# A change to a kernel

A Trainium2 kernel in Tile. Each change is traced through the code before it is run; then its result is given, and at the end why.

## The inputs

From the reference program:

~~~python
kernel_name = 'mk_macaron_d4_jaxref_r8_8adc66'
~~~

The reference program's inputs, by name, type and shape:

~~~text
L0_attn_x: float32 [4, 512, 128]
L0_attn_w_qkv: float32 [384, 128]
L0_attn_w_out: float32 [128, 128]
L0_attn_rel_emb: float32 [129, 8]
L0_ffn_input_patterns: float32 [1024, 128]
L0_ffn_process_input_weights: float32 [512, 1024]
L0_ffn_process_values: float32 [512, 64]
L0_ffn_output_input_weights: float32 [1024, 64]
L0_ffn_output_patterns: float32 [1024, 128]
L1_attn_Wq: float32 [128, 128]
L1_attn_Wk: float32 [128, 128]
L1_attn_Wv: float32 [128, 128]
L1_attn_Wo: float32 [128, 128]
L1_attn_Wb: float32 [128, 16]
L1_attn_bb: float32 [16]
L1_ffn_in_proj_w: float32 [384, 128]
L1_ffn_in_proj_b: float32 [384]
L1_ffn_out_proj_w: float32 [128, 128]
L1_ffn_out_proj_b: float32 [128]
L1_ffn_gate_w: float32 [8, 128]
L1_ffn_gate_b: float32 [8]
L1_ffn_expert_w: float32 [8, 128, 128]
L1_ffn_expert_b: float32 [8, 128]
L1_ffn_ln1_w: float32 [128]
L1_ffn_ln1_b: float32 [128]
L1_ffn_ln2_w: float32 [128]
L1_ffn_ln2_b: float32 [128]
L2_attn_Wqkv: float32 [384, 128]
L2_attn_Wout: float32 [128, 128]
L2_ffn_router_w: float32 [128, 8]
L2_ffn_router_b: float32 [8]
L2_ffn_w1: float32 [8, 128, 1024]
L2_ffn_b1: float32 [8, 1024]
L2_ffn_w2: float32 [8, 512, 128]
L2_ffn_b2: float32 [8, 128]
L3_attn_Wq: float32 [128, 128]
L3_attn_bq: float32 [128]
L3_attn_Wk: float32 [128, 128]
L3_attn_bk: float32 [128]
L3_attn_Wv: float32 [128, 128]
L3_attn_bv: float32 [128]
L3_attn_Wo: float32 [128, 128]
L3_attn_bo: float32 [128]
L3_ffn_wqkv: float32 [2, 128, 1536]
L3_ffn_q_scale: float32 [2, 64]
L3_ffn_k_scale: float32 [2, 64]
L3_ffn_wo: float32 [2, 512, 128]
L3_ffn_ln_g: float32 [2, 128]
L3_ffn_ln_b: float32 [2, 128]
L3_ffn_w1: float32 [2, 128, 682]
L3_ffn_b1: float32 [2, 682]
L3_ffn_w2: float32 [2, 341, 128]
L3_ffn_b2: float32 [2, 128]
~~~

## The kernel

This version passes the check below. Parts that the changes do not touch are left out, as marked.

~~~python
import math
from collections import deque
from contextlib import contextmanager
import numpy as np
import concourse.bass as bass
import concourse.tile as tile
from concourse import mybir
from concourse._compat import with_exitstack
from concourse.bass import ts
from concourse.masks import make_identity
F32, I32 = mybir.dt.float32, mybir.dt.int32
AF = mybir.ActivationFunctionType
ALU = mybir.AluOpType
AX = mybir.AxisListType
P = 128
B, S, D, H, HD = 4, 512, 128, 16, 8
NT = B * S // P
# ... lines 18 to 23 left out
HCH = [(0, 128), (128, 128), (256, HID - 256)]
KI, KP, KO = 128, 64, 128
SLOTS = NT + 7
class Columns:
    def __init__(self, blocks):
        self.at, self.n = {}, 0
        for name, width in blocks:
            self.at[name] = (self.n, self.n + width)
            self.n += width
    def __call__(self, t, name):
        a, b = self.at[name]
        return t[:, a:b]
    def pack(self, parts):
        out = np.zeros((P, self.n), np.float32)
        for name, (a, b) in self.at.items():
# ... lines 39 to 47 left out
W0 = Columns([
    ("ip", 1024), ("piw", 8 * 512), ("pv", 4 * 64), ("oiw", 1024), ("op", 8 * 128),
    ("wqkv", 384), ("wo", 128), ("E", 512),
# ... lines 51 to 78 left out
def tile_macaron(ctx, tc, x_in, const_in, vec_in, w0_in, ws_in, ws3_in, w2f_in, w3_in, out):
    nc = tc.nc
    pool = lambda name, **kw: tc.tile_pool(name=name, bufs=1, **kw)
    keep = ctx.enter_context(pool("keep"))
    dram = ctx.enter_context(pool("dram", space=bass.MemoryType.DRAM))
    psum = {}
    @contextmanager
    def banks(name, **bufs):
        with pool(name, space=bass.MemoryType.PSUM) as p:
# ... lines 88 to 96 left out
    w0 = keep.tile([P, WA], F32, tag="wa", name="w0")
    for a, b in ((W0.at["ip"][0], W0.at["ip"][1]), (W0.at["piw"][0], W0.at["op"][1]), (W0.at["wqkv"][0], W0.n)):
# ... lines 99 to 113 left out
    yT = keep.tile([P, B, S], F32, name="yT")
    yTf = yT.rearrange("p b s -> p (b s)")
    last_evac = [0]
    def evac(dst, src):
        last_evac[0] ^= 1
        if last_evac[0]:
            nc.scalar.copy(dst, src)
# ... lines 121 to 126 left out
    def mm_in_order(dst, lhsT, rhs, start=True, stop=True):
        tc.keep_in_program_order(nc.tensor.matmul(dst, lhsT=lhsT, rhs=rhs, start=start, stop=stop))
# ... lines 129 to 134 left out
    def inverse_root(sb, dst, src, name, op, c, eng=None):
# ... lines 136 to 141 left out
        for i in range(3):
            to = dst if i == 2 else yy
            eng.tensor_mul(t, yy, yy)
            if eng is nc.vector:
                eng.scalar_tensor_tensor(t, t, -0.5, xx, ALU.mult, ALU.mult)
                eng.scalar_tensor_tensor(to, t, 1.5, yy, ALU.add, ALU.mult)
            else:
                eng.tensor_mul(t, t, xx)
                eng.tensor_scalar(t, t, -0.5, 1.5, ALU.mult, ALU.add)
                eng.tensor_mul(to, t, yy)
# ... lines 152 to 165 left out
    def to_yT():
        for b in range(B):
# ... lines 168 to 170 left out
            evac(yT[:, b, :], pt)
    def statistics(src, b, eng=None):
# ... lines 173 to 180 left out
    def scaled(dst, src, b, stats):
        mv, r = stats
# ... lines 183 to 185 left out
    def normalize(dst, src, b, eng=None):
        scaled(dst, src, b, statistics(src, b, eng))
    def turn(b):
# ... lines 189 to 191 left out
        nc.scalar.copy(yT[:, b, :], pt)
# ... lines 193 to 202 left out
    def tick(busy=False):
        clock[0] += 1
        for c in list(chains):
# ... lines 206 to 208 left out
    def leave_normed(b, spare, gap, eng=None):
        st = []
        spare(1, lambda: st.append(statistics(x, b, eng)), False)
        def scale():
            scaled(y, x, b, st[0])
            ready.add(b)
        spare(gap, scale, False)
        spare(gap, lambda: turn(b))
    ready = set()
    def finish_chains(b=None):
        for c in list(chains):
# ... lines 220 to 239 left out
    def project_out(sb, o, rec, wo):
        ao = sb.tile([P, D], F32, tag="ao", name="ao", bufs=2)
        if rec is None:
            nc.vector.tensor_copy(ao, o)
        else:
            nc.vector.tensor_mul(
                ao.rearrange("p (h d) -> p h d", d=HD), o.rearrange("p (h d) -> p h d", d=HD), bcast(rec, HD)
            )
        pt = bank("t", "pt_o")
        transpose(pt[:, :D], ao)
        aoT = sb.tile([P, P], F32, tag="aoT", name="aoT", bufs=2)
        nc.scalar.copy(aoT, pt[:, :D])
        po = bank("m", "po")
        mm(po[:, :D], aoT, wo)
        return po[:, :D]
    def softmax_heads(sb, s, n):
# ... lines 256 to 259 left out
        nc.scalar.activation(s, s, AF.Exp, scale=SC8)
# ... lines 261 to 282 left out
    def l0_ffn(tag):
        with pool(tag) as sb:
            begin(sb)
            acc = sb.tile([P, 8, B], F32, name="acc")
            ip = W0(w0, "ip")
            for c in range(8):
                for b in range(B):
                    pa = bank("s", "pa")
                    mm(pa, ip[:, ts(c, P)], yT[:, b, :])
                    ga = sb.tile([P, S], F32, tag="ga", name="ga", bufs=2)
                    nc.scalar.activation(ga, pa, AF.Gelu, accum_out=acc[:, c, b : b + 1])
            def top(vals, n, k, name):
                w = sb.tile([B, n], F32, tag=f"w{n}", name=f"w_{name}")
                first = None
                for i in range(k // 8):
                    m8 = sb.tile([B, 8], F32, tag=f"m8{min(i, 1)}", name="m8", bufs=2)
                    nc.vector.max(m8, vals if i == 0 else w)
                    nc.vector.match_replace(w, m8, vals if i == 0 else w, GONE)
                    first = m8 if first is None else first
                return w, first
            def masked(w, vals, n, name, **kw):
                r = sb.tile([B, n], F32, tag=f"r{n}", name=name)
                nc.vector.scalar_tensor_tensor(r, w, GONE, vals, ALU.is_equal, ALU.mult, **kw)
                return r
            def columns(row, n, name):
                pt = bank("t", "pt_c")
                for c in range(n):
                    transpose(pt[:, ts(c, B)], row[:, ts(c, P)])
                r = sb.tile([P, n, B], F32, tag="cols", name=name, bufs=2)
                nc.vector.tensor_copy(r, pt[:, : n * B].rearrange("p (n b) -> p n b", b=B))
                return r
            ra = sb.tile([B, 1024], F32, tag="ra", name="ra")
            for half in range(2):
                pt = bank("t", "pt_a")
                for c in range(4):
                    transpose(pt[:B, ts(c, P)], acc[:, half * 4 + c, :])
                nc.vector.tensor_scalar_mul(ra[:, ts(half, 512)], pt[:B, :], 1.0 / S)
            w, _ = top(ra, 1024, KI, "in")
            reprT = columns(masked(w, ra, 1024, "repr"), 8, "reprT")
            pp = bank("m", "pp")
            piw = W0(w0, "piw").rearrange("p (c n) -> p c n", n=512)
            for c in range(8):
                mm(pp[:B, :], reprT[:, c, :], piw[:, c, :], c == 0, c == 7)
            pa = sb.tile([B, 512], F32, name="pact")
            nc.scalar.activation(pa, pp[:B, :], AF.Gelu)
            w, first = top(pa, 512, KP, "proc")
            nm = sb.tile([B, 1], F32, name="nm")
            nc.vector.tensor_scalar_mul(nm, first[:, 0:1], -1.0)
            ea = sb.tile([B, 512], F32, name="ea")
            nc.scalar.activation(ea, pa, AF.Exp, bias=nm)
            sm = sb.tile([B, 1], F32, name="sm")
            pw = masked(w, ea, 512, "pw", accum_out=sm)
            nc.vector.reciprocal(sm, sm)
            nc.vector.tensor_scalar_mul(pw, pw, sm)
            pwT = columns(pw, 4, "pwT")
            pg = bank("m", "pg")
            pv = W0(w0, "pv").rearrange("p (c n) -> p c n", n=64)
            for c in range(4):
                mm(pg[:64, :B], pv[:, c, :], pwT[:, c, :], c == 0, c == 3)
            agg = sb.tile([64, B], F32, name="agg")
            nc.vector.tensor_copy(agg, pg[:64, :B])
            oa = sb.tile([B, 1024], F32, tag="ra", name="oa")
            oiw = W0(w0, "oiw")
            for half in range(2):
                po = bank("m", "po0")
                mm(po[:B, :], agg, oiw[:64, ts(half, 512)])
                nc.scalar.activation(oa[:, ts(half, 512)], po[:B, :], AF.Gelu)
            w, _ = top(oa, 1024, KO, "out")
            oT = columns(masked(w, oa, 1024, "osel"), 8, "oT")
            po = bank("m", "po1")
            op = W0(w0, "op").rearrange("p (c n) -> p c n", n=D)
            for c in range(8):
                mm(po[:B, :D], oT[:, c, :], op[:, c, :], c == 0, c == 7)
            o4 = sb.tile([B, D], F32, name="o4")
            nc.vector.tensor_copy(o4, po[:B, :D])
            pb = bank("m", "pb")
            selb = const("selb")
            for b in range(B):
                mm(pb[:, ts(b, D)], selb[:B, ts(b, P)], o4)
            for b in range(B):
                xb = x[:, ts(b, TB), :]
                nc.vector.scalar_tensor_tensor(xb, rows(pb[:, ts(b, D)], TB), 0.5, xb, ALU.mult, ALU.add)
    def l0_attn():
        pin = tc.keep_in_program_order
# ... lines 367 to 373 stand in the diff
                v2s.append(sb.tile([P, 16, 8, 2 * VW], F32, name=f"v2{i}"))
                nc.gpsimd.memset(v2s[i], 0.0)
                nc.gpsimd.memset(v2s[i][0:64, :, :, HD : HD + 1], 1.0)
                nc.gpsimd.memset(v2s[i][64:128, :, :, VW + HD : 2 * VW], 1.0)
                kms.append(sb.tile([P, 4, 32 + S], F32, name=f"km{i}"))
                nc.gpsimd.memset(kms[i][:, :, 0:32], 0.0)
            skews = []
# ... lines 381 to 387 stand in the diff
                if stats[b]:
                    scaled(y, x, b, stats[b])
# ... lines 390 to 395 stand in the diff
                qT[b] = sb.tile([P, S], F32, tag="qT", name="qT", bufs=2)
                pin(nc.scalar.copy(qT[b], pq))
            def relative(n):
# ... lines 399 to 417 stand in the diff
                    nc.sync.dma_start(rel[n // 2][32 * c : 32 * c + 32, n % 2, :], src)
            def keys(b):
                pk = bank("m", "pk")
                mm_in_order(pk, wqkv[:, 128:256], yT[:, b, :])
                for j in range(4):
                    to, mj = kms[b % 2][:, j, 32:], kmask[:, j : j + 1]
                    if j % 2:
                        pin(nc.scalar.activation(to, pk, AF.Copy, scale=mj))
                    else:
                        pin(nc.vector.tensor_scalar_mul(to, pk, mj))
# ... lines 428 to 438 stand in the diff
                    for h in range(2):
                        pin(nc.scalar.copy(to[64 * h : 64 * h + 64, :, VW * h : VW * h + HD], src[64 * h : 64 * h + 64, :, h, :]))
                else:
                    a = const("pm2")
                    mask = bass.AP(a.tensor, a.offset, [list(a.ap[0]), [0, 32], [HD, 2], [1, HD]])
                    pin(nc.vector.tensor_mul(to.rearrange("p n (g c) -> p n g c", c=VW)[:, :, :, :HD], src, mask))
            def scores(n):
                if n % 2:
                    return
                b = n // TB
                pg = [bank("s", "pg0") for _ in range(4)]
                for t2 in range(2):
                    for c in range(4):
                        for g in range(4):
                            k = 32 * ((n % TB + t2) * 4 + c)
                            mm_in_order(
                                pg[g][32 * c : 32 * c + 32, ts(t2, 256)].rearrange("p (j k) -> p j k", k=64),
                                qT[b][32 * g : 32 * g + 32, k : k + 32], kms[b % 2][32 * g : 32 * g + 32, :, k : k + 64],
                            )
                s = sb.tile([P, 2, H, 64], F32, tag="s", name="s", bufs=3)
                for g in range(4):
                    pin(nc.vector.tensor_add(
                        s[:, :, ts(g, 4), :].rearrange("p t h k -> p t (h k)"),
                        pg[g].rearrange("p (t n) -> p t n", t=2), rel[n // 2][:, :, ts(g, 256)],
                    ))
                for i in range(2):
                    mx = sb.tile([P, H], F32, tag="mx", name="mx", bufs=3)
                    si = s[:, i, :, :]
                    pin(nc.vector.tensor_reduce(mx, si, AX.X, ALU.max))
                    nc.gpsimd.tensor_sub(si, si, bcast(mx, 64))
                    steps[n + i] = si
            def exponentials(n):
                pin(nc.scalar.activation(steps[n], steps[n], AF.Exp, scale=SC8))
            def turn_weights(n):
                s = steps[n].rearrange("p (a h) k -> p a (h k)", h=2)
                PT = sb.tile([P, 8, P], F32, tag="PT", name="PT", bufs=2)
                for half in range(2):
                    pt = bank("t", "pt0")
                    for i in range(4):
                        transpose_in_order(pt[:, ts(i, P)], s[:, 4 * half + i, :])
                    pin(nc.scalar.copy(PT[:, ts(half, 4), :].rearrange("p a b -> p (a b)"), pt))
                steps[n] = PT
            def with_values(n):
                b, t = n // TB, n % TB
                PT = steps.pop(n)
                po = bank("m", "po_l0")
                for hp in range(8):
                    for c in range(4):
                        mm_in_order(
                            po[32 * c : 32 * c + 32, ts(hp, 2 * VW)], PT[:, hp, ts(c, 32)], v2s[b % 2][:, t * 4 + c, hp, :]
                        )
                o = po[:, : H * VW].rearrange("p (h c) -> p h c", c=VW)
                rec = sb.tile([P, H], F32, tag="rec", name="rec", bufs=2)
                pin(nc.vector.reciprocal(rec, o[:, :, HD]))
                if t == 0:
                    ao[b] = sb.tile([P, TB, D], F32, tag="ao", name="ao", bufs=2)
                pin(nc.vector.tensor_mul(ao[b][:, t, :].rearrange("p (h d) -> p h d", d=HD), o[:, :, :HD], bcast(rec, HD)))
            def turn_sums(b):
                pt = bank("m", "pt_o")
                for t in range(TB):
                    transpose_in_order(pt[:, ts(t, P)], ao[b][:, t, :])
                aoT[b] = sb.tile([P, S], F32, tag="aoT", name="aoT", bufs=2)
                pin(nc.scalar.copy(aoT[b], pt))
            def output(b):
                po = bank("m", "po")
                for t in range(TB):
                    mm_in_order(po[:, ts(t, D)], aoT[b][:, ts(t, P)], wo)
                xb = x[:, ts(b, TB), :].rearrange("p t d -> p (t d)")
# ... lines 507 to 513 stand in the diff
            stages = (
                (scores, 0), (exponentials, 1), (relative, -4), (turn_weights, 2), (None, 0), (with_values, 3),
                (relative_by_key, -3),
            )
            for n in range(-9, NT + 4):
                for place, (part, lag) in enumerate(stages):
                    if part and 0 <= n - lag < NT:
                        part(n - lag)
                    for f, at, when in parts:
                        b, rest = divmod(n - at, TB)
                        if place == when and not rest and 0 <= b < B:
                            f(b)
                    if n >= 0 or place == 0:
                        tick()
    def masked_keys(sb, src):
        km = sb.tile([P, 4, S], F32, tag="km", name="km", bufs=2)
        for j in range(4):
            mj = kmask[:, j : j + 1]
            if j % 2:
                nc.scalar.activation(km[:, j, :], src, AF.Identity, scale=mj)
            else:
                nc.vector.tensor_scalar_mul(km[:, j, :], src, mj)
        return km
    LEAD = 5
    VW = HD + 1
    MIX = dict(k=1, q=2, o=1, m=1)
    def marked_keys(sb, src, bias):
        km = sb.tile([P, 4, S], F32, tag="km", name="km", bufs=2)
        for j in range(4):
            mj, bj = kmask[:, j : j + 1], bias[:, j : j + 1]
            if j % 2:
                nc.scalar.activation(km[:, j, :], src, AF.Identity, scale=mj, bias=bj)
            else:
                nc.vector.tensor_scalar(km[:, j, :], src, mj, bj, ALU.mult, ALU.add)
        return km
    def attention_tiles(sb):
        vh, nm = [], []
        for i in range(2):
            v = sb.tile([P, TB, H * VW + 32 - VW], F32, tag=f"vh{i}", name=f"vh{i}")
            nc.gpsimd.memset(v, 1.0)
            vh.append(v)
            n = sb.tile([P, TB, P], F32, tag=f"nm{i}", name=f"nm{i}")
            nc.gpsimd.memset(n, 0.0)
            nm.append(n)
        return vh, nm
    def values(vh, b, wv, bias):
        pv = bank("m", "pv")
        for t in range(TB):
            mm_in_order(pv[:, ts(t, D)], yT[:, b, ts(t, P)], wv)
        b3 = bass.AP(bias.tensor, bias.offset, [list(bias.ap[0]), [0, TB], [HD, H], [1, HD]])
        nc.vector.tensor_add(
            vh[:, :, : H * VW].rearrange("p t (h c) -> p t h c", c=VW)[:, :, :, :HD],
            pv.rearrange("p (t h d) -> p t h d", h=H, d=HD), b3,
        )
    def dense_attention(sb, prepare, finish, wo, masked):
        vhs, nms = attention_tiles(sb)
        seqs, units = {}, [(b, j) for b in range(B) for j in range(4)]
        n_steps = TB * len(units)
        qxs, PTs, pos, later = {}, {}, {}, {}
        order = [0, 3, 2, 1]
        def seq(b):
            if b not in seqs:
                seqs[b] = {"vh": vhs[b % 2], "ao": sb.tile([P, TB, D], F32, tag="ao", name="ao", bufs=2)}
            return seqs[b]
        def maxima(step, half):
            (b, j), qt = units[step // TB], order[step % TB]
            qT, km = seqs[b]["q"], seqs[b]["k"]
            nk = (qt + 1) * P if masked else S
            pq = bank("q", "pq_at")
            for i in range(2):
                g = half * 2 + i
                mm_in_order(
                    pq[:, i * 512 : i * 512 + nk],
                    qT[32 * g : 32 * g + 32, ts(qt, P)], km[32 * g : 32 * g + 32, j, :nk],
                )
            nm = nms[j % 2]
            if not masked:
                a = nm[:, qt, 0:1]
                to = bass.AP(a.tensor, a.offset + 64 * half + HD * (j ^ 1), [list(a.ap[0]), [32, 2]])
                nc.vector.tensor_reduce(to, pq.rearrange("p (i n) -> p i n", i=2), AX.X, ALU.max)
                return
            for i in range(2):
                at = 64 * half + 32 * i + HD * (j ^ 1)
                s = sb.tile([P, S], F32, tag="s", name="s")
                nc.vector.tensor_tensor_reduce(
                    s[:, :nk], pq[:, i * 512 : i * 512 + nk], causal[:, S - nk :], 1.0, -BIG, ALU.add, ALU.max,
                    nm[:, qt, at : at + 1],
                )
        def queries(u):
# ... lines 603 to 620 left out
        def weights(step, half, pk):
            q0 = step % TB * P if masked else 0
            PT = sb.tile([P, 2, S], F32, tag="PT", name="PT", bufs=4)
            nc.scalar.activation(PT[:, :, q0:], pk[:, :, q0:], AF.Exp, scale=SC8)
# ... lines 625 to 630 left out
        def with_values(step, half):
# ... lines 632 to 636 left out
            PT = PTs.pop((step, half))
            for i in range(2):
                g = half * 2 + i
                at = (4 * g + j) * VW
                mm_in_order(
                    pos[u][32 * g : 32 * g + 32, q0:], seqs[b]["vh"][:, kt, at : at + 32], PT[:, i, q0:],
                    kt == 0, kt == TB - 1,
                )
        def end(u):
            b, j = units[u]
            ao, oT = seqs[b]["ao"], oTs.pop(u)
# ... lines 648 to 653 left out
            nc.vector.tensor_mul(
                ao.rearrange("p t (g c) -> p (t g) c", c=32)[:, :, HD * j : HD * j + HD], o3[:, :, 0:HD], bcast(rec, HD)
            )
        def output(b):
            pt = bank("m", "pt_ao")
            for t in range(TB):
                transpose_in_order(pt[:, ts(t, P)], seqs[b]["ao"][:, t, :])
            aoT = sb.tile([P, S], F32, tag="oT", name="aoT")
            nc.scalar.copy(aoT, pt)
            seqs[b]["aoT"] = aoT
        def project(b):
            po = bank("m", "po_ao")
            for t in range(TB):
                mm_in_order(po[:, ts(t, D)], seqs[b]["aoT"][:, ts(t, P)], wo)
# ... lines 668 to 670 left out
        for u, (b, j) in enumerate(units):
            n = TB * u
            later.setdefault((n - 1, 0), []).append(lambda u=u: queries(u))
# ... lines 674 to 677 left out
            if j == 0:
                for at, f in prepare(b, seq(b)["vh"], seq(b)):
                    if b or at >= -LEAD:
                        later.setdefault((n + math.floor(at), int(at % 1 * 2)), []).append(f)
                    else:
                        f()
        for n in range(-LEAD, n_steps + 5):
            for half in range(2):
# ... lines 686 to 690 left out
                if 1 <= n <= n_steps:
                    with_values(n - 1, half)
                    if half and n % TB == 0:
                        u = n // TB - 1
                        oTs[u] = sb.tile([P, S], F32, tag="oT", name="oT")
                        nc.scalar.copy(oTs[u], pos.pop(u))
# ... lines 697 to 701 left out
    def l1_ffn(tag, xb):
        with pool(tag) as sb, banks(tag + "ps", **MIX):
# ... lines 704 to 706 left out
            def prepare(b, vh, seq):
                def norm():
                    seq["ready"] = take(b)
                    if not seq["ready"]:
                        seq["stats"] = statistics(x, b, nc.gpsimd if b else nc.vector)
                def scale():
                    if not seq["ready"]:
                        scaled(y, x, b, seq.pop("stats"))
                def features():
                    if not seq["ready"]:
                        turn(b)
                def rotate():
                    pw = bank("m", "pw")
                    mm_in_order(pw, const("perm"), yT[:, b, :])
# ... lines 721 to 723 left out
                    nc.gpsimd.tensor_mul(t2, yT[:, b, :], CT)
                    nc.vector.tensor_add(seq["in"], seq["in"], t2)
                def queries():
                    pq = bank("m", "pq1")
                    mm_in_order(pq, WS(ws, "1f_wq"), seq["in"])
                    seq["q"] = sb.tile([P, S], F32, tag="qT", name="qT", bufs=2)
                    nc.scalar.activation(seq["q"], pq, AF.Identity, bias=bq)
                def keys():
# ... lines 732 to 734 left out
                    nc.scalar.copy(kT, pk)
                    seq["k"] = marked_keys(sb, kT, bkm)
                return (
                    (-19, norm), (-17.5, scale), (-16, features), (-13.5, rotate), (-11.5, queries), (-9.5, keys),
# ... lines 739 to 746 left out
    def l1_experts(sb, b):
# ... lines 748 to 757 left out
        def gates():
            pl = bank("m", "pl")
            for t in range(TB):
                mm_in_order(pl[:, ts(t, 8)], yT[:, b, ts(t, P)], WS(ws, "gate"))
# ... lines 762 to 778 left out
        def turn_gates():
# ... lines 780 to 783 left out
            nc.scalar.copy(st["gT"], pt[:8, :])
# ... lines 785 to 789 left out
        def experts(t):
            pe = bank("q" if "q" in psum["bufs"] else "d", "pe1")
            for half in range(2):
                mm_in_order(pe[:, ts(half, 512)], yT[:, b, ts(t, P)], ew[:, ts(half, 512)])
# ... lines 794 to 812 left out
    def l1_attn():
        with pool("l1a") as sb, banks("l1aps", d=2, m=3, o=1):
# ... lines 815 to 819 left out
            seqs, steps = {}, {}
            def project(n):
# ... lines 822 to 830 left out
                mm_in_order(pq[:, :400], yT[:, b, ts(t, P)], w)
                nc.scalar.activation(sq[:, t, :], pq[:, 0:256], AF.Square)
                nc.scalar.copy(qkv[:, t, :], pq[:, :400])
                if t == TB - 1:
                    scale(b)
            def scale(b):
# ... lines 837 to 846 left out
                for t in range(TB):
                    a = vm[:, t, 0, 0:1]
                    to = bass.AP(a.tensor, a.offset, [list(a.ap[0]), [32, 4], [D + HD, 4], [1, HD]])
                    nc.vector.tensor_mul(
                        to, qkv[:, t, 256:384].rearrange("p (g j d) -> p g j d", g=4, j=4),
                        beta[:, t, :].rearrange("p (g j) -> p g j", g=4)[:, :, :, None].to_broadcast([P, 4, 4, HD]),
                    )
            def to_features(n):
# ... lines 855 to 860 left out
                nc.scalar.copy(qkT.rearrange("p a b -> p (a b)"), pt[:, 0:256])
                qm = sb.tile([P, 4, P], F32, tag="qm", name="qm", bufs=2)
                nc.vector.tensor_tensor(qm, rows(qkT[:, 0, :], 4), bcast(kmask, P), ALU.mult)
                steps[n] = {"qkT": qkT, "qm": qm}
            def scores(n):
                qkT, qm = steps[n]["qkT"], steps[n].pop("qm")
                PT = sb.tile([P, H, P], F32, tag="PT", name="PT", bufs=2)
                for half in range(2):
# ... lines 869 to 875 left out
                    to = PT[:, ts(half, 8), :]
                    if half:
                        nc.scalar.copy(to.rearrange("p h l -> p (h l)"), pss)
                        nc.gpsimd.affine_select(
                            to, to, pattern=[[0, 8], [1, P]], base=0, channel_multiplier=-1, compare_op=ALU.is_ge, fill=0.0
                        )
                    else:
                        nc.vector.tensor_mul(to, pss.rearrange("p (h l) -> p h l", l=P), rows(const("m1"), 8))
                steps[n]["PT"] = PT
            def with_values(n):
                b, t = n // TB, n % TB
                vm, st = vms[b % 2], steps[n]
# ... lines 888 to 896 left out
                if t < TB - 1:
                    pst = bank("o", "pst")
                    a = vm[:, t, 0, 0:1]
                    v = bass.AP(a.tensor, a.offset, [list(a.ap[0]), [32, 4], [D + HD, 4], [1, HD]])
# ... lines 901 to 907 left out
                nc.scalar.copy(oT, po[:, :P])
                steps[n] = {"oT": oT}
            def output(n):
                b, t = n // TB, n % TB
                pz = bank("m", "pz_1a")
                mm_in_order(pz[:, :D], steps.pop(n)["oT"], wo)
# ... lines 914 to 924 left out
    def l2_ffn(tag):
        with pool(tag) as sb, banks(tag + "ps", d=2, t=2, m=2):
# ... lines 927 to 944 left out
            before = sb.tile([P, NT, 8], F32, name="before")
# ... lines 946 to 966 left out
            to = sb.tile([P, NT, 8], F32, name="to")
            nc.vector.scalar_tensor_tensor(to, rows(base, NT), float(P), pos[:, 0:128].rearrange("p (t e) -> p t e", e=8), ALU.mult, ALU.add)
            nc.vector.tensor_mul(to, to, oh)
            di, qi = sb.tile([P, NT], I32, name="di"), sb.tile([P, NT], I32, name="qi")
            df, slot, place = (sb.tile([P, NT], F32, name=n) for n in ("df", "slot", "place"))
            nc.vector.tensor_reduce(df, to, AX.X, ALU.add)
# ... lines 973 to 991 left out
            def load(s):
                e = nc.values_load(ei[0:1, s : s + 1], engines=[mybir.EngineType.SP], min_val=0, max_val=7)
                w[s] = sb.tile([P, W2F.n], F32, tag="w", name="w", bufs=5)
                nc.sync.dma_start(w[s], w2f_in[bass.ds(e, 1), :, :].rearrange("e p n -> (e p) n"))
            def fetch(s):
                xg = sb.tile([P, D], F32, tag="xg", name="xg", bufs=4)
                nc.gpsimd.indirect_dma_start(xg, None, yd[:, :], bass.IndirectOffsetOnAxis(ap=come[:, s : s + 1], axis=0))
                xT[s] = xg
            def to_features(s):
# ... lines 1001 to 1003 left out
                nc.scalar.copy(xT[s], pt[:, :P])
# ... lines 1005 to 1024 left out
            def send(s):
                nc.gpsimd.indirect_dma_start(od[:, :], bass.IndirectOffsetOnAxis(ap=go[:, s : s + 1], axis=0), out_rows.pop(s), None)
# ... lines 1027 to 1033 left out
    def l2_attn():
        with pool("l2a") as sb:
            begin(sb)
            for b in range(B):
                qk = []
                for n in "qk":
                    p1, p2 = bank("s", "p1"), bank("s", "p2")
                    mm(p1, WS(ws, f"2a_{n}"), yT[:, b, :])
                    mm(p2, WS(ws, f"2a_{n}s"), yT[:, b, :])
# ... lines 1043 to 1048 left out
                qT = qk[0]
                km = masked_keys(sb, qk[1])
                v4 = sb.tile([P, 16, D], F32, tag="v4", name="v4")
                for n4 in range(4):
                    pv = bank("t", "pv2")
                    for i in range(4):
                        n = n4 * 4 + i
                        for r in range(4):
                            mm(pv[32 * r : 32 * r + 32, ts(i, D)], yT[:, b, ts(n, 32)], WS(ws, "2a_v"))
                    nc.vector.tensor_mul(
                        v4[:, ts(n4, 4), :], pv.rearrange("p (n d) -> p n d", d=D), rows(const("pm4"), 4)
                    )
                s = sb.tile([P, TB, 512], F32, tag="s", name="s")
                for g in range(4):
                    pss = bank("s", "ps_2a")
                    for t in range(TB):
                        for c in range(4):
                            n = t * 4 + c
                            mm(
                                pss[32 * c : 32 * c + 32, ts(t, P)].rearrange("p (j k) -> p j k", k=32),
                                qT[32 * g : 32 * g + 32, ts(n, 32)],
# ... lines 1070 to 1078 left out
                for t in range(TB):
# ... lines 1080 to 1082 left out
                    PT = sb.tile([P, 4, P], F32, tag="PT", name="PT", bufs=2)
# ... lines 1084 to 1091 left out
    def l3_attn():
        with pool("l3a") as sb:
            with banks("l3apa", **MIX):
                def prepare(b, vh, seq):
                    def first(n):
                        p1 = bank("m", "p1")
                        mm_in_order(p1, WS3(ws3, f"3a_{n}"), yT[:, b, :])
                        seq[n] = sb.tile([P, S], F32, tag=f"t{n}", name="t1", bufs=2)
                        nc.vector.scalar_tensor_tensor(seq[n], p1, WS3(ws3, f"3a_b{n}"), CT, ALU.add, ALU.mult)
                    def second(n):
                        p2 = bank("m", "p2")
                        mm_in_order(p2, WS3(ws3, f"3a_{n}s"), yT[:, b, :])
# ... lines 1104 to 1119 left out
    def l3_ffn(w3, tag, first):
        with pool(tag) as sb, banks(tag + "ps", d=3, m=2):
# ... lines 1122 to 1131 left out
            def act_copy(dst, src):
                tc.keep_in_program_order(nc.scalar.copy(dst, src))
# ... lines 1134 to 1144 left out
            def open_unit(u):
# ... lines 1146 to 1149 left out
                shift(hT, yT[:, b, :])
# ... lines 1151 to 1153 left out
            def project(step):
# ... lines 1155 to 1160 left out
                pv = bank("m", "pv3")
                mm_in_order(pv, h, W(l, "wv"))
# ... lines 1163 to 1180 left out
                act_copy(v, pv)
# ... lines 1182 to 1188 left out
            def to_features(step):
# ... lines 1190 to 1197 left out
                qT = sb.tile([P, 4, P], F32, tag="qT", name="qT", bufs=3)
                act_copy(qT.rearrange("p c n -> p (c n)"), pt[:, 0:512])
# ... lines 1200 to 1203 left out
                s_state[step]["qT"] = qT
            def weights(step):
                u, t = step // TB, step % TB
                qT, kT = s_state[step].pop("qT"), u_state[u]["kT"]
                ps = pair("ps3")
                for fc in range(4):
                    for w in range(2):
                        for r in range(2):
                            at = r * 512 + fc * P
                            k0 = t * P + w * 64
                            mm_in_order(
                                ps[64 * w : 64 * w + 64, at : at + P],
                                qT[64 * r : 64 * r + 64, fc, ts(w, 64)], kT[64 * r : 64 * r + 64, fc, k0 : k0 + P],
# ... lines 1217 to 1231 left out
            def turn_weights(step):
# ... lines 1233 to 1236 left out
                PT = sb.tile([P, 8, P], F32, tag="PT", name="PT", bufs=2)
                act_copy(PT.rearrange("p h n -> p (h n)"), pt)
                s_state[step]["PT"] = PT
            def with_values(step):
                u, t = step // TB, step % TB
                st = s_state[step]
                PT = st["PT"]
# ... lines 1244 to 1256 left out
            def attended(u):
# ... lines 1258 to 1262 left out
                z = yT[:, b, :]
# ... lines 1264 to 1275 left out
            def variance(u):
                sq = u_state[u].pop("sq")
                pv = bank("m", "pvar")
                for t in range(TB):
                    mm_in_order(pv[:, 2 * t : 2 * t + 2], sq[:, ts(t, P)], onesm[:, 0:2])
                rs = sb.tile([P, TB], F32, tag="rs", name="rs", bufs=2)
                nc.vector.tensor_copy(rs, pv[:, : 2 * TB].rearrange("p (t i) -> p t i", i=2)[:, :, 0])
# ... lines 1283 to 1295 left out
            def hidden(u, c):
                l, b = units[u]
                at, n = HCH[c]
# ... lines 1299 to 1302 left out
                mm_in_order(p[:n, 0:512], w1[:, HID + at : HID + at + n], h2)
                mm_in_order(p[:n, 512:1024], w1[:, at : at + n], h2)
# ... lines 1305 to 1309 left out
            def close_unit(u):
# ... lines 1311 to 1313 left out
                z = yT[:, b, :]
# ... lines 1315 to 1319 left out
            def leave(b):
                pt = bank("m", "pt_z")
                for t in range(TB):
                    transpose_in_order(pt[:, ts(t, P)], yT[:, b, ts(t, P)])
# ... lines 1324 to 1361 left out
        w3 = keep.tile([P, WA], F32, tag="wa", name="w3")
# ... lines 1363 to 1407 left out
def _rotary_tables():
# ... lines 1409 to 1416 left out
    scale = base[None, :] ** power[:, None]
    scale = np.concatenate([scale, scale], -1)
    sign = np.where(np.arange(64) < 32, -1.0, 1.0)[None, :]
    c, s = np.cos(freqs), np.sin(freqs) * sign
    tabs = np.stack([8 * c * scale, c / scale, 8 * s * scale, s / scale], 1).astype(f)
# ... lines 1422 to 1424 left out
def _layouts(d):
# ... lines 1426 to 1431 left out
    w0 = W0.pack({
        "ip": d["L0_ffn_input_patterns"].T, "piw": _chunks(d["L0_ffn_process_input_weights"].T),
        "pv": _chunks(d["L0_ffn_process_values"]), "oiw": d["L0_ffn_output_input_weights"].T,
        "op": _chunks(d["L0_ffn_output_patterns"]), "wqkv": qkv0.T, "wo": d["L0_attn_w_out"].T,
# ... lines 1436 to 1503 left out
~~~

## The check

Each version is built for the chip and then run in the instruction-level simulator with its race detector on. The run must end, and the outputs must be finite and agree with the reference within bounds. A version can fail by a data race, a semaphore race, a deadlock, NaN or inf, wrong values, a read of memory that it has not written, or a refusal by the build. The simulator fills memory that was never written with NaN and refuses most reads of bytes that still belong to an earlier tile. Tile gives a tile its slot at its first write; tiles of one tag take their slots in the order in which the code first writes them, while other ready work may be reordered; a deadlock over slots is found when the kernel is built.

## Change 1, to the kernel above

~~~diff
--- before.py
+++ after.py
@@ -367,7 +367,7 @@
         with pool("l0a") as sb:
             wqkv, wo, E = W0(w0, "wqkv"), W0(w0, "wo"), W0(w0, "E")
             qes, v2s, kms = [], [], []
-            for i in range(3):
+            for i in range(2):
                 qes.append(sb.tile([P, H, 64], F32, name=f"qe{i}"))
                 nc.gpsimd.memset(qes[i], NEG)
             for i in range(2):
@@ -381,7 +381,7 @@
             for b in range(B):
                 skews.append(dram.tile([1, 32 + S * 1024], F32, tag=f"skew{b}", name=f"skew{b}"))
                 nc.sync.dma_start(skews[b][:, 0:32], qes[0][0:1, 0, 32:64])
-            stats, qT, steps, rel, ao, aoT = {}, {}, {}, {}, {}, {}
+            stats, twice, qT, steps, rel, ao, aoT = {}, {}, {}, {}, {}, {}, {}
             def stat(b):
                 stats[b] = None if take(b) else statistics(x, b, None if b else nc.vector)
             def scale(b):
@@ -390,6 +390,16 @@
             def features(b):
                 if stats[b]:
                     turn(b)
+            def repeated(b):
+                twice[b] = sb.tile([P, 16, P], F32, tag="twice", name="twice")
+                a = yT[:, b, 0:1]
+                for n, to in (([[0, 4], [1, 32]], twice[b][:, 0, :]), ([[32, 15], [0, 2], [1, 64]], twice[b][:, 1:, :])):
+                    src = bass.AP(a.tensor, a.offset, [list(a.ap[0])] + n)
+                    if len(n) == 2:
+                        to = to.rearrange("p (r k) -> p r k", k=32)
+                    else:
+                        to = to.rearrange("p n (r k) -> p n r k", k=64)
+                    pin(nc.scalar.copy(to, src))
             def queries(b):
                 pq = bank("m", "pq")
                 mm_in_order(pq, wqkv[:, 0:128], yT[:, b, :])
@@ -399,19 +409,19 @@
                 b, t = n // TB, n % TB
                 pe = bank("m", "pe")
                 mm_in_order(pe, qT[b][:, ts(t, P)], E)
-                qe, pe3 = qes[n % 3][:, :, 0:32], pe.rearrange("p (h o) -> p h o", o=32)
+                qe, pe3 = qes[n % 2][:, :, 0:32], pe.rearrange("p (h o) -> p h o", o=32)
                 if t == 0:
                     pin(nc.vector.tensor_add(qe, pe3, rows(const("m0o"), H)))
                 else:
                     pin(nc.scalar.copy(qe, pe3))
                 at = 32 + t * P * 1024
                 nc.sync.dma_start(
-                    skews[b][0, at : at + P * 1024].rearrange("(p n) -> p n", p=P), qes[n % 3].rearrange("p h o -> p (h o)")
+                    skews[b][0, at : at + P * 1024].rearrange("(p n) -> p n", p=P), qes[n % 2].rearrange("p h o -> p (h o)")
                 )
             def relative_by_key(n):
                 b, t = n // TB, n % TB
                 if n % 2 == 0:
-                    rel[n // 2] = sb.tile([P, 2, 1024], F32, tag="rel", name="rel", bufs=3)
+                    rel[n // 2] = sb.tile([P, 2, 1024], F32, tag="rel", name="rel", bufs=2)
                 flat = skews[b][0, 0:1]
                 for c in range(4):
                     src = bass.AP(flat.tensor, flat.offset + 31 + (t * P + 32 * c) * 1024, [[1023, 32], [1, 1024]])
@@ -428,11 +438,7 @@
             def values(b, n4):
                 pv = bank("m", "pv")
                 for i in range(4):
-                    n = n4 * 4 + i
-                    m = 64 if n else 32
-                    for a in range(0, P, m):
-                        k = max(32 * n - 32, 0)
-                        mm_in_order(pv[a : a + m, ts(i, D)], yT[:, b, k : k + m], wqkv[:, 256:384])
+                    mm_in_order(pv[:, ts(i, D)], twice[b][:, n4 * 4 + i, :], wqkv[:, 256:384])
                 to = v2s[b % 2][:, ts(n4, 4), :, :].rearrange("p n g c -> p (n g) c")
                 src = pv.rearrange("p (n g d) -> p n g d", g=2, d=HD)
                 if n4 % 2:
@@ -507,7 +513,7 @@
                 pin(nc.vector.tensor_add(xb, po, xb))
                 leave_normed(b, chain(b), 4)
             parts = [
-                (stat, -9, 4), (scale, -8, 4), (features, -7, 4), (queries, -6, 4), (keys, -4, 4),
+                (stat, -9, 4), (scale, -8, 4), (features, -7, 4), (queries, -6, 4), (keys, -4, 4), (repeated, -4, 6),
                 (lambda b: values(b, 0), -3, 4), (lambda b: values(b, 1), -2, 4), (lambda b: values(b, 2), -1, 4),
                 (lambda b: values(b, 3), 0, 4), (turn_sums, 7, 4), (output, 7, 6),
             ]
~~~

### Trace

1. Hunks in order.
- `qes` goes from three tiles to two, each [P, 16, 64] F32.
- The dict `twice` is added.
- `repeated(b)` is added: tag `twice`, [P, 16, 128] F32, one slot because `pool` sets `bufs=1`, written by two pinned ScalarE copies from `yT`.
- `relative` indexes `qes[n % 2]`.
- Tag `rel` goes from three slots to two.
- `values` issues one 128-row matmul per `i` from `twice[b]`, in place of two or four smaller ones from `yT`.
- `parts` gains `(repeated, -4, 6)`.

2. Unpacking and names. The dict line has seven names, `stats, twice, qT, steps, rel, ao, aoT`, and seven `{}`. Before it had six and six. `twice[b]` is set in `repeated` and read in `values`. The only printed readers of `qes` are the `skews` initial DMA (`qes[0]`) and `relative`, whose index `n % 2` is 0 or 1. No reader of `qes[2]` remains.

3. Space per partition. `qes` loses 16·64·4 = 4096 B. `rel` loses 2·1024·4 = 8192 B. `twice` adds 16·128·4 = 8192 B. The pool shrinks by 4096 B, so the space that fitted before still fits.

4. Addresses in `repeated`. `a = yT[:, b, 0:1]` starts at column 0 of sequence b, and dim 0 is the tensor's own partition entry, `list(a.ap[0])`.
- First pair: source [[0,4],[1,32]] is [P,4,32], columns 0..31 four times. The destination `twice[b][:, 0, :]` is [P,128], rearranged with k=32 to [P,4,32]. Shapes agree.
- Second pair: source [[32,15],[0,2],[1,64]] is [P,15,2,64]. The destination `twice[b][:, 1:, :]` is [P,15,128], rearranged with k=64 to [P,15,2,64]. Shapes agree.
- The last source element is 32·14 + 63 = 511, inside S = 512, so nothing runs into sequence b+1 or past the row.
- `len(n) == 2` selects the first form and the second has length 3, so the branches match.

5. Operand legality. Partition plus three free dims is within the 4-D layout the SBUF page describes, and later dims stay on the same partition there, which is what is wanted. A zero step appears on the source only; the destination names each element once. Both operands are fp32 in SBUF, which ScalarE may read and write. Together the copies cover 128 + 1920 = 2048 elements, the whole tile, so no NaN fill remains.

6. Do the matmuls give the same values? For n = 0 the old code used m = 32, a = 0, 32, 64, 96, k = 0: output row a+r came from token r. Now column 32q+r of `twice[:, 0]` is token r, so row 32q+r is the same. For n = 1 the old code used m = 64, a = 0 and 64, k = 0; the new block index 0 starts at 0. For n = 7, k was 192; new block 6 starts at 32·6 = 192. For n = 15, k was 448; new block 14 starts at 448. Every row matches.

7. Matmul form. lhsT is [128, 128], rhs is `wqkv[:, 256:384]` at [128, 128], and the output is 128 partitions by 128 columns. Four of these fill 512 fp32, exactly one bank. Each uses the defaults `start=True, stop=True`. Does the second one's clear of the bank's bits damage the first? The PSUM page says the clear touches bits, not data, and none of these groups accumulates later. The columns `ts(i, D)` are disjoint, so the four results stand side by side. The row-block writes that used to share the bank are gone, and all come from one engine in order.

8. Is `twice` ready before use, and free before rewrite? `repeated(b)` runs at n = 4b−4, place 6. `stages` has seven entries, so place 6 exists.
- b = 0: `repeated` at n = −4 place 6; `values` at −3, −2, −1, 0, all place 4. The write comes first.
- b = 1: `repeated(1)` at n = 0 place 6. The last reader of `twice[0]`, `values(0, 3)`, is at n = 0 place 4, traced before it.
- b = 3: `repeated(3)` at n = 8 place 6, after `values(2, 3)` at n = 8 place 4; its readers are at 9 to 12. The loop goes to NT+3 = 19.
With one slot, each new first write waits for readers already traced.

9. Can that wait close a cycle? The copy of `repeated(1)` is pinned on ScalarE and waits for the matmuls of `values(0, 3)`. Those are pinned earlier on TensorE, and wait for a `pv` bank whose earlier reader was also traced earlier, and for `twice[0]`. Each dependency points backwards in program order, and the pins follow that order, so no loop appears. Moving `repeated` one place block earlier than `values(b, 3)` would have broken this; place 6 against 4 keeps it.

10. `yT` for `repeated`. `features(b)` runs at n = 4b−7 and turns the features if `stats[b]` is set. When it is None, `take(b)` supplied them; its body is left out, but `queries(b)` at 4b−6 and `keys(b)` at 4b−4 place 4 read the same `yT[:, b, :]` before `repeated`. The next writer is `leave_normed` from `output(b)` at 4b+7. The old `values` read `yT` until 4b, so the new read window is shorter, and Tile orders the later write after the copies.

11. `rel` with two slots. `relative_by_key(m)` runs at n = m−3 place 6; `scores(m)` with m even reads `rel[m // 2]` at n = m place 0. For m = 0: `rel[0]` is first written at −3, its second half at −2, read at 0. `rel[1]` is first written at −1. `rel[2]` is first written at n = 1 place 6, after the read of `rel[0]` at n = 0. Middle: `rel[4]` (m = 8) at n = 5 takes the slot of `rel[2]`, read at n = 4. Last: `rel[7]` at n = 11 takes that of `rel[5]`, read at 10. At most two are live, and for its slot the DMA waits only on earlier adds.

12. `qes` with two tiles. `relative(m)` writes columns 0:32 and then a DMA reads the tile; `relative(m+2)` rewrites it. The semaphore wait on that DMA is Tile's, from tile access history. Columns 32:64 keep NEG from the memset, now done for both tiles. Parity alternation costs only overlap. The `skews` contents are unchanged per row.

13. Weighing. Values, coverage, shapes and space all close. The riskiest new access is the single-slot rewrite of `twice` by `repeated(b+1)`, closed by `(repeated, -4, 6)` standing after `(lambda b: values(b, 3), 0, 4)` in the same trip. What stays open is only left-out helper code. The forecast is that the version passes.

Verdict before the run: it passes the check (chance of passing: 94 in 100).

### Result

The version passed the check.

## Why change 1 passed

A near version deadlocked:

~~~text
DeadlockException: Deadlock detected!
Tile w3_2719 (needed by I-2720, InstDMACopy from kernel.py::1369) is waiting for a slot of tag 'wa' of pool 'keep' (bufs=1); all of that tag's slots are held by w0_64.
Tile twice_1312 (needed by I-1313, InstTensorCopy from kernel.py::402) is waiting for a slot of tag 'twice' (without tag= or offset=, a tile's tag is its name) of pool 'l0a' (bufs=1); all of that tag's slots are held by twice_934.
If the tiles on a line above must be live at the same time, raise bufs= for their tag or give some of them another tag.
  line 1505, in kernel: with tile.TileContext(nc) as tc:
~~~

From that version to this one:

~~~diff
--- before.py
+++ after.py
@@ -514,5 +514,5 @@
                 leave_normed(b, chain(b), 4)
             parts = [
-                (stat, -9, 4), (scale, -8, 4), (features, -7, 4), (queries, -6, 4), (repeated, -5, 4), (keys, -4, 4),
+                (stat, -9, 4), (scale, -8, 4), (features, -7, 4), (queries, -6, 4), (keys, -4, 4), (repeated, -4, 6),
                 (lambda b: values(b, 0), -3, 4), (lambda b: values(b, 1), -2, 4), (lambda b: values(b, 2), -1, 4),
                 (lambda b: values(b, 3), 0, 4), (turn_sums, 7, 4), (output, 7, 6),
~~~

The risk lies in `twice`, whose pool sets `bufs=1`: four tiles share one slot. The first write of `twice[b+1]`, by `pin(nc.scalar.copy(to, src))`, needs every matmul of `values(b, 0)` to `values(b, 3)` on `twice[b]` behind it. The entry `(repeated, -4, 6)` gives that. For b=1 it runs at n=0, place 6, and `values(0, 3)` runs at n=0, place 4. Later sequences repeat this four trips apart.

The near version had `(repeated, -5, 4)`, so `repeated(1)` ran at n=-1, place 4. It came ahead of `values(0, 2)` in the same trip and of `values(0, 3)` at n=0. Both still had to read the old tile. The message shows a refill of this kind waiting, for another sequence: `twice_1312`, needed by I-1313, waits for the slot held by `twice_934`. Likely the pinned copy blocks later pinned ScalarE work, and the remaining matmuls of `values` come to depend on that work through the banks or the pinned order. The message does not print that part of the cycle. The `wa` line, `w3_2719` waiting for `w0_64`, is likely a consequence: `wqkv` is a view of `w0`, and its readers never finish. The rule comes from the code's order and the message: a tile in a single slot must be written after the last reader of its predecessor in pinned program order, where that reader depends on work pinned behind the write.

The trace in hindsight. Step 8 decided it: it set `repeated(1)` at n=0, place 6, against `values(0, 3)` at n=0, place 4, and `repeated(3)` at n=8 against `values(2, 3)`. Step 9 added that the dependencies point backwards and named the earlier placement as what would break; the near run bears that out. Step 10 rested in part on the left-out body of `take`, and step 9 on the left-out bodies behind the banks. The pass settles both for the simulator, and for the build also the two-slot `rel` of step 11. It settles nothing about a chip.

To carry over. When a change adds a tile with one slot that is refilled for each sequence by pinned instructions, list the trip and place of each refill and of the predecessor's last reader, and check that the refill comes later in program order.
